# A change to a kernel

A Trainium2 kernel in raw Bass. Each change is traced through the code before it is run; then its result is given, and at the end why.

## The inputs

From the reference program:

~~~python
kernel_name = 'mk_adj_preln_d2_adj_r2_5b7474'
_drawn_inputs = setup_inputs
def setup_inputs(seed: int=0):
    np.random.seed(seed)
    _w = jnp.asarray
    def _rec_inputs():
        import jax
        import jax.numpy as jnp
        _gk = jax.random.key(seed)
        x = -0.000929 + 1 * jax.random.normal(jax.random.fold_in(_gk, 1), (4096, 128), jnp.float32)
        _w = (1.0 + jnp.arange(4096, dtype=jnp.float32)) ** (-0.5)
        _w = _w / _w.mean()
        _pij = jnp.clip(0.000976562 * _w[:, None] * _w[None, :], 0.0, 1.0)
        _a = jax.random.uniform(jax.random.fold_in(_gk, 2), (4096, 4096)) < _pij
        adj = _a.astype(jnp.int32)
        return (x, adj)
    x, adj = _rec_inputs()
    def _L0_gnn_setup():
        import jax, jax.numpy as jnp
        import numpy as np
        NEG_INF = -9000000000000000.0
        ALPHA = 0.2
        key = jax.random.key(seed)
        k1, k2, k3, k4 = jax.random.split(key, 4)
        N, F_IN, H, D = (4096, 128, 4, 32)
        h = jax.random.normal(k1, (N, F_IN), dtype=jnp.float32)
        adj = jax.random.randint(k2, (N, N), 0, 2, dtype=jnp.int32)
        W = jax.random.normal(k3, (F_IN, H * D), dtype=jnp.float32) * (1.0 / np.sqrt(F_IN))
        a = jax.random.normal(k4, (1, H, 2 * D), dtype=jnp.float32)
        return {'h': h, 'adj': adj, 'W': W, 'a': a}
    _L0_gnn_all = _L0_gnn_setup()
    _L0_gnn_in = {k: v for k, v in _L0_gnn_all.items() if k in ('W', 'a')}
    del _L0_gnn_all
    def _L1_gnn_setup():
        import jax, jax.numpy as jnp
        import numpy as np
        from jax import lax
        N = 4096
        D = 128
        CHUNK = 128
        key = jax.random.key(seed)
        k1, k2 = jax.random.split(key)
        x = jax.random.normal(k1, (N, D), dtype=jnp.float32)
        adj = jax.random.randint(k2, (N, N), 0, 2, dtype=jnp.int32)
        return {'x': x, 'adj': adj}
    _L1_gnn_all = _L1_gnn_setup()
    _L1_gnn_in = {k: v for k, v in _L1_gnn_all.items() if k in ()}
    del _L1_gnn_all
    return {'x': x, 'adj': adj, 'L0_gnn_W': _L0_gnn_in['W'], 'L0_gnn_a': _L0_gnn_in['a']}
def setup_inputs(seed=0):
    import zlib
    import numpy as np
    out = dict(_drawn_inputs(seed))
    spreads = {}
    factors = {}
    for name, (base, spread) in spreads.items():
        noise = np.random.default_rng([zlib.crc32(name.encode()), seed]).standard_normal(out[name].shape)
        drawn = base * np.exp(spread * noise) if base else spread * noise
        out[name] = jnp.asarray(drawn.astype(out[name].dtype))
    for name, factor in factors.items():
        out[name] = (out[name] * factor).astype(out[name].dtype)
    return out
~~~

## The kernel

This version passes the check below. Parts that the changes do not touch are left out, as marked.

~~~python
import itertools
from contextlib import ExitStack
import concourse.bass as bass
from concourse import mybir
F32 = mybir.dt.float32
I32 = mybir.dt.int32
I16 = mybir.dt.int16
BF16 = mybir.dt.bfloat16
F16 = mybir.dt.float16
ALU = mybir.AluOpType
ACT = mybir.ActivationFunctionType
AX = mybir.AxisListType.X
P = 128
# ... lines 14 to 23 left out
def general_path(nc, x, adj, W, a, out):
    N, D = x.shape
    H = a.shape[1]
    HD = a.shape[2] // 2
    T = N // P
# ... lines 29 to 33 left out
    with ExitStack() as top:
# ... lines 35 to 42 left out
        xs = sb("xs", [P, T, D])
# ... lines 44 to 58 left out
        def layernorm(tag, load_x):
            with ExitStack() as ctx:
# ... lines 61 to 69 left out
                def _(sp):
                    if load_x:
                        sp.dma_start(wx[:, 0:D], W).then_inc(w_in, 16)
                        sp.dma_start(abc[:, :], a.rearrange("o h k -> o (h k)").broadcast_to([P, 2 * D])).then_inc(w_in, 16)
                        sp.dma_start(xs[:, :, :], x_v).then_inc(x_in, 16)
# ... lines 75 to 84 left out
                def _(dve):
# ... lines 86 to 97 left out
                    for c in range(NC_):
                        g = slice(c * G, c * G + G)
                        ch.step(nc.vector.tensor_reduce(st[:, 0, g], xs[:, g, :], AX, ALU.add))
                        ch.step(nc.vector.tensor_scalar(st[:, 0, g], st[:, 0, g], 1.0 / D, None, ALU.mult))
                        nc.vector.tensor_tensor(hn[:, g, :], xs[:, g, :],
# ... lines 103 to 114 left out
                def _(act):
                    for c in range(NC_):
                        g = slice(c * G, c * G + G)
# ... lines 118 to 162 left out
        def dense_attention():
            with ExitStack() as ctx:
# ... lines 165 to 178 left out
                def _(dve):
                    nc.vector.memset(hp[:, :], 0.0).then_inc(tile_done, 1)
                    dve.wait_ge(tile_done, 1)
                    with dve.Fori(0, T) as t:
# ... lines 183 to 197 left out
                        xt = xs[:, bass.ds(t, 1), :].rearrange("p o d -> p (o d)")
# ... lines 199 to 207 left out
                def _(act):
                    with act.Fori(0, T) as t:
                        for h in range(H):
                            act.wait_ge(e_ready, t * H + h + 1)
                            nc.scalar.activation(u[:, :], u[:, :], ACT.Exp, bias=nmax[:, h:h + 1],
# ... lines 213 to 243 left out
        def dense_max():
            with ExitStack() as ctx:
                def sem(name):
                    return ctx.enter_context(nc.semaphore(f"g1_{name}"))
                NB = 4
                mask_in = [sem(f"mask_in{b}") for b in range(NB)]
                row_done = sem("row_done"); copied = sem("copied"); tr_done = sem("tr_done"); summed = sem("summed"); out_done = sem("out_done")
# ... lines 251 to 253 left out
                def _(sp):
# ... lines 255 to 258 left out
                    sp.wait_ge(summed, T)
# ... lines 260 to 262 left out
                def _(dve):
# ... lines 264 to 272 left out
                        nc.vector.tensor_scalar(outT[:, bass.ds(i * NB, NB)], pooled[:, 0:NB], 1.0, None, ALU.mult).then_inc(copied, NB)
                        dve.wait_ge(copied, i * NB + 2 * NB)
                    for t in range(T):
                        dve.wait_ge(tr_done, t + 1)
                        nc.vector.tensor_tensor(hn[:, t, :], ps[:, t % 4, 0:D], xs[:, t, :], ALU.add).then_inc(summed, 1)
                @block.tensor
                def _(pe):
                    pe.wait_ge(copied, N + NB)
                    for t in range(T):
                        if t >= 4:
                            pe.wait_ge(summed, t - 3)
                        nc.tensor.transpose(ps[:, t % 4, 0:P], outT[:, t * P:(t + 1) * P], ident[:, :]).then_inc(tr_done, 1)
        layernorm("ln0", True)
# ... lines 286 to 308 stand in the diff
BIG = 1e30
WORD = 2.0 ** -25
class Plan:
    def __init__(self, tiles):
        self.batches = edge_batches(tiles)
        self.units = [u for b in self.batches for u in b]
        self.n, self.nb = len(self.units), len(self.batches)
        self.unit0, self.size, self.at, self.block0, self.free_after = [], [], [], [], []
        self.off = []
        self.unit_block0 = []
        n = un = 0
        for k, batch in enumerate(self.batches):
            size = sum(u[5] for u in batch)
            self.unit0.append(un)
            un += len(batch)
            self.size.append(size)
            self.block0.append(n)
            offs = [sum(u[5] for u in batch[:j]) for j in range(len(batch))]
# ... lines 327 to 333 stand in the diff
            for k in user:
                self.at.append(at)
                at += self.size[k]
                self.free_after.append(users[i - 3][-1] if i >= 3 else -1)
        self.ring = sum(room)
        self.word_at, self.word_room = [], 0
        for k, batch in enumerate(self.batches):
            at = 0 if k == self.nb - 1 else self.word_room
            for u in batch:
                self.word_at.append(at)
                at += 8 * u[4]
            self.word_room = max(self.word_room, at)
        self.blocks = n
        self.last = [max(i for i in range(self.n) if self.units[i][0] == t) for t in range(tiles)]
        self.batch_of_unit = [k for k, b in enumerate(self.batches) for _ in b]
    def steps(self, k):
        u = self.batches[min(k, self.nb - 1)][0]
        return u[4] - 1 if flat(u) else 0
# ... lines 352 to 358 stand in the diff
    N, D = x.shape
    H = a.shape[1]
    HD = a.shape[2] // 2
    T = N // P
    WX = D + 2 * H
    C = N // BITS
    plan = Plan(T)
    RING = plan.ring
    NV, NB, NBT = plan.n, plan.blocks, plan.nb
    MAXB = max(g[5] for g in plan.units)
    NA = 6
    wh_table = nc.dram_tensor("wh_table", [N, WX], F32).ap()
    h1_table = nc.dram_tensor("h1_table", [N, D], F32).ap()
# ... lines 372 to 377 left out
    xs = sb("xsf", [P, T, D])
# ... lines 379 to 383 left out
    def edge_attention():
      with ExitStack() as ctx:
# ... lines 386 to 389 left out
        U = max(len(b) for b in plan.batches)
        XW = max(len(b) * plan.wide(k) for k, b in enumerate(plan.batches))
        SK = max(sum(u[5] for u in b) * b[0][3] for b in plan.batches)
        UK = max(len(b) * b[0][3] for b in plan.batches)
# ... lines 394 to 423 left out
        part = sbl("part", [P, max(len(b) * b[0][4] for b in plan.batches)])
        place = sbl("place", [P, max(plan.size[k] * max(1, plan.steps(k)) for k in range(plan.nb))])
# ... lines 426 to 431 left out
        E2 = sbl("E2", [P, SK * H])
        em = sbl("em", [P, UK, H])
        prod = E2[:, 0:SK]
        wsel = sbl("wsel", [P, max(len(b) * b[0][3] for b in plan.batches if 8 * b[0][4] > b[0][3])])
        mv = sbl("mv", [P, 8, H])
        mrow = sbl("mrow", [P, U, H])
        mrem = sbl("mrem", [P, U, H])
        m3 = sbl("m3", [P, 2, U, 3, H], BF16)
# ... lines 440 to 448 left out
        h1b = sbl("h1b", [P, U, D])
# ... lines 450 to 455 left out
        bias = sbl("bias", [P, T])
# ... lines 457 to 466 left out
        wh_stored, ident_ready, summed, c0_pool = sem("wh_stored"), sem("ident_ready"), sem("summed"), sem("c0_pool")
        mean_done, mean_ready, s_copied = sem("mean_done"), sem("mean_ready"), sem("s_copied")
        x_ready, off_done, r_ready, xb_ready = sem("x_ready"), sem("off_done"), sem("r_ready"), sem("xb_ready")
        mid_ready, near_ready = sem("mid_ready"), sem("near_ready")
        none_ready, dnone_ready = sem("none_ready"), sem("dnone_ready")
        sel_read, sel_done, oqt_done, oq_ready, idx_ready = sem("sel_read"), sem("sel_done"), sem("oqt_done"), sem("oq_ready"), sem("idx_ready")
        gathered = [sem(f"gathered{b}") for b in range(2)]
        e2_ready, rowe_done, max_ready, mback_done = sem("e2_ready"), sem("rowe_done"), sem("max_ready"), sem("mback_done")
        d_ready, p_ready, g_ready, agg_done = sem("d_ready"), sem("p_ready"), sem("g_ready"), sem("agg_done")
        ag_ready = sem("ag_ready")
        hp_ready, ex_ready, var1_ready, rstd1_ready = sem("hp_ready"), sem("ex_ready"), sem("var1_ready"), sem("rstd1_ready")
        h1_ready, h1_stored = sem("h1_ready"), sem("h1_stored")
        block = ctx.enter_context(nc.Block("edges0"))
        oq_n = [0]
        for k in range(NBT):
            oq_n.append(oq_n[-1] + -(-plan.size[k] // 8))
        gat_need, tot = [], [0, 0]
        for k in range(NBT):
            tot[k % 2] += 16 * plan.size[k]
            gat_need.append(tot[k % 2])
        NWH = sum(len(tile_rows(wh_table, t, t + 4)) for t in range(0, T, 4))
        POINTS = 4
        POOL_LN = T // 8 - 1
        NCONST = 1 + BITS + 8 + 1
        TAKE = [3, 4, 4, 4, 4, 4, 4, 4]
        TAKE += [T - 1 - sum(TAKE)]
        def taken(k, j):
            if k < 0:
                return plan.last[0] + 1
            part = TAKE[k] * (j + 1) // POINTS if k < len(TAKE) and (k or j >= 2) else 0
            tiles = sum(TAKE[:k]) + part
            return plan.last[min(tiles, T - 1)] + 1
        def words_done(k, j):
            return max([t for t in range(T) if plan.last[t] < taken(k, j)], default=-1)
        def words_free(k, j):
            return min(words_done(k, j) + 2, T - 1)
        assert all(taken(k, POINTS - 2) >= plan.unit0[k + 1] + len(plan.batches[k + 1]) for k in range(NBT - 1))
        @block.sync
        def _(sp):
            sp.dma_start(wx[:, 0:D], W).then_inc(w_in, 16)
            sp.dma_start(abc[:, :], a.rearrange("o h k -> o (h k)").broadcast_to([P, 2 * D])).then_inc(w_in, 16)
            def load_adj(m):
# ... lines 509 to 511 left out
                (_, rows), = tile_rows(adj, t, t + 1)
                sp.dma_start(adjt[:, m % NA, :], rows[:, 0, c:c + N // 2]).then_inc(adj_in[m % NA], 16)
            for c in range(4):
                for ts, rows in tile_rows(x, c * T // 4, (c + 1) * T // 4):
                    sp.dma_start(xs[:, ts, :], rows).then_inc(x_in[c], 16)
# ... lines 517 to 521 left out
        def _(pool):
# ... lines 523 to 549 left out
            pool.wait_ge(consts, NCONST)
            for c in range(4):
                g = slice(c * T // 4, (c + 1) * T // 4)
                pool.wait_ge(var0_ready, c + 1)
                for t in range(c * T // 4, c * T // 4 + POOL_LN):
                    last = nc.gpsimd.tensor_scalar(hn[:, t, :], xs[:, t, :], agg[:, t, 0:1], 0.0, ALU.subtract, ALU.max)
                last.then_inc(c0_pool, 1)
                nc.gpsimd.tensor_tensor(rstd[:, g], veps[:, g], half[:, g], ALU.pow).then_inc(rstd0_ready, 1)
            for g in range(1, T // 4):
                pool.wait_ge(whx_ready, 4 * g + 4)
                nc.gpsimd.tensor_tensor(whsum, whx[:, 0:4, 0:D] if g == 1 else whsum, whx[:, 4 * g:4 * g + 4, 0:D], ALU.add
                                        ).then_inc(summed, 1)
                pool.wait_ge(summed, g)
            pool.wait_ge(wh_stored, 16 * NWH)
# ... lines 564 to 570 stand in the diff
                if k < NBT:
# ... lines 572 to 577 stand in the diff
                                                bass.IndirectOffsetOnAxis(ap=idx[:, n:n + 1], axis=0)
                                                ).then_inc(gathered[k % 2], 16)
        @block.scalar
        def _(act):
            def sum_words(t):
                act.wait_ge(words_used, plan.last[t] + 1)
                nc.scalar.activation(ps[:, t % 2, :], ps[:, t % 2, :], ACT.Copy, accum_out=sums[:, t:t + 1]).then_inc(words_summed, 1)
            def wh_out(g):
                act.wait_ge(mm0_done, g + 1)
                if g % 2 == 0:
                    act.wait_ge(rstd0_ready, g // 2 + 1)
                for k in range(4):
                    t = 4 * g + k
                    w = ps[:, 2 + 2 * (g % 2) + k // 2, (k % 2) * WX:(k % 2 + 1) * WX]
                    nc.scalar.activation(whx[:, t, :], w, ACT.Copy, scale=rstd[:, t:t + 1]).then_inc(whx_ready, 1)
            def store_wh(g):
                act.wait_ge(whx_ready, 4 * g + 4)
                for ts, rows in tile_rows(wh_table, 4 * g, 4 * g + 4):
                    act.dma_start(rows, whx[:, ts, :]).then_inc(wh_stored, 16)
# ... lines 597 to 601 left out
                    nc.scalar.copy(hTb[:, 4 * (g % 2):4 * (g % 2) + 4, :], ps[:, 6 + g % 2, :].rearrange("p (k q) -> p k q", k=4)
                                   ).then_inc(hT_ready, 1)
                if g >= 1:
                    wh_out(g - 1)
                if g >= 2:
                    store_wh(g - 2)
            store_wh(T // 4 - 1)
            summed_to = -1
            def sum_words_to(last):
                nonlocal summed_to
                while summed_to < min(last, T - 1):
                    summed_to += 1
                    sum_words(summed_to)
# ... lines 615 to 622 stand in the diff
            def distances(k):
                for u in range(len(plan.batches[k])):
                    at, B = plan.off[k][u] * P, plan.batches[k][u][5]
                    act.wait_ge(mid_ready, k + 1)
                    if k:
                        act.wait_ge(r_ready, plan.unit0[k])
                    nc.scalar.activation(near[:, at:at + B * P], iota2[:, 0:B * P], ACT.Abs, bias=mid[:, u:u + 1],
                                         scale=per_n[:, u:u + 1]).then_inc(near_ready, 1)
            def one_hots(k):
                for j in range(0, plan.size[k], 8):
                    nb = min(8, plan.size[k] - j)
# ... lines 634 to 639 stand in the diff
            def exponentials(k):
                for j in plan.whole(k):
                    act.wait_ge(d_ready, j + 1)
                    bl = slice(plan.at[j], plan.at[j] + plan.size[j])
                    nc.scalar.activation(G[:, bl, D:D + H], dq[:, bl, :], ACT.Exp).then_inc(p_ready, 1)
# ... lines 645 to 670 stand in the diff
                diagonals(k - 2)
                if k < NBT:
                    distances(k)
                sum_words_to(words_done(k, 0))
                exponentials(k - 2)
                if k < NBT:
                    one_hots(k)
                sum_words_to(words_done(k, 1))
                if k == 1:
                    act.wait_ge(wh_stored, 16 * NWH)
                    act.wait_ge(mean_done, 1)
# ... lines 682 to 690 stand in the diff
                if t >= 2:
                    pe.wait_ge(words_summed, t - 1)
                o = ps[:, t % 2, :]
                for k in range(BITS):
                    m = 2 * t + k // 4
                    if k % 4 == 0:
                        pe.wait_ge(adj_in[m % NA], 16 * (m // NA + 1))
                    bits = adjt[:, m % NA, (k % 4) * C:(k % 4 + 1) * C].bitcast(F16).rearrange("p (c h) -> p c h", h=2)[:, :, 0]
                    nc.tensor.matmul(o, packw[:, k, :], bits, start=(k == 0), stop=False)
                nc.tensor.matmul(o, ones_b[:, :], cnum[:, :], start=False, stop=True).then_inc(packed, 1)
            def means():
                pe.wait_ge(summed, T // 4 - 1)
                for k in range(4):
                    last = nc.tensor.matmul(ps[:, 7, 0:D], avg[:, :], whsum[:, k, :], start=(k == 0), stop=(k == 3))
                last.then_inc(mean_done, 1)
# ... lines 706 to 731 left out
            pe.wait_ge(whx_ready, T)
            packs = 0
            def pack_to(last):
                nonlocal packs
                while packs < last:
                    packs += 1
                    pack(packs)
            def offsets(k):
                nu, K = len(plan.batches[k]), plan.batches[k][0][3]
                pe.wait_ge(x_ready, k + 1)
                if k:
                    pe.wait_ge(sel_read, k)
                Xk = X[:, k % 2, 0:nu * plan.wide(k)].rearrange("p (u w) -> p u w", u=nu)
# ... lines 745 to 757 stand in the diff
            def select(k):
                W_ = plan.wide(k)
                pe.wait_ge(xb_ready, k + 1)
                for u, unit in enumerate(plan.batches[k]):
                    pe.wait_ge(r_ready, plan.unit0[k] + u + 1)
                    for b in range(unit[5]):
                        o = plan.off[k][u] + b
                        for h in range(2):
                            nc.tensor.matmul(ps[:, 2, o * W_:(o + 1) * W_], Rm[:, plan.at[k] + o, :],
                                             Xb[:, h, u * W_:(u + 1) * W_], start=(h == 0), stop=False)
                        last = nc.tensor.matmul(ps[:, 2, (o + 1) * W_ - H:(o + 1) * W_], Rm[:, plan.at[k] + o, :],
                                                s3b[:, u, :], start=False, stop=True)
                last.then_inc(sel_done, 1)
# ... lines 771 to 773 left out
                    if n >= 2:
                        pe.wait_ge(oq_ready, n - 1)
                    for b in range(j, min(j + 8, plan.size[k])):
                        last = nc.tensor.transpose(ps[:, 5 - 2 * (n % 2), :].bitcast(BF16)[:, (b - j) * P:(b - j + 1) * P],
                                                   Rm[:, plan.at[k] + b, :], identb[:, :])
                    last.then_inc(oqt_done, 1)
            def scores_by_row(j):
                Kj = plan.batches[j][0][3]
                pe.wait_ge(e2_ready, j + 1)
                pe.wait_ge(oq_ready, oq_n[j + 1])
                for u, unit in enumerate(plan.batches[j]):
                    for b in range(unit[5]):
                        o = plan.off[j][u] + b
# ... lines 787 to 795 stand in the diff
                    blocks = [plan.at[j] + plan.off[j][u] + b for j in plan.whole(k)
                              for u, unit in enumerate(plan.batches[j]) if unit[0] == t for b in range(unit[5])]
                    for n, b in enumerate(blocks):
                        nc.tensor.matmul(ps[:, 6 + t % 2, 0:D + H], OQ[:, b, :], G[:, b, 0:D + H], start=(n == 0), stop=False)
                    if t == 0:
# ... lines 801 to 821 stand in the diff
            ch = Chain(dve, chain)
            step = ch.step
            V = nc.vector
            def mark(ins):
                ch.n += 1
                ins.then_inc(chain, 1)
                return ch.n
            def need(n):
                dve.wait_ge(chain, n)
            def apart(ins):
                n = mark(ins)
                yield
                need(n)
            def together(*stages):
                stages = list(stages)
                while stages:
                    stages = [st for st in stages if next(st, True) is None]
# ... lines 839 to 852 left out
            for c in range(4):
                dve.wait_ge(x_in[c], 16 * len(tile_rows(x, c * T // 4, (c + 1) * T // 4)))
                ts = range(c * T // 4, (c + 1) * T // 4)
                for t in ts:
                    n = mark(V.bn_stats(stats[:, t % 8, :], xs[:, t, :]))
# ... lines 858 to 861 left out
                g = slice(ts[0], ts[-1] + 1)
                V.tensor_scalar(veps[:, g], agg[:, g, 1], EPS, None, ALU.add).then_inc(var0_ready, 1)
                for t in ts[POOL_LN:]:
                    last = V.tensor_scalar(hn[:, t, :], xs[:, t, :], agg[:, t, 0:1], 0.0, ALU.subtract, ALU.max)
# ... lines 866 to 880 left out
            def extract(k):
                batch = plan.batches[k]
                nu, K, GR = len(batch), batch[0][3], batch[0][4]
# ... lines 884 to 929 left out
                if steps:
                    cg = part[:, 0:nu * GR].rearrange("p (u g) -> p u g", u=nu)
# ... lines 932 to 936 left out
            def rows_of_edges(k):
                batch = plan.batches[k]
                nu, K = len(batch), batch[0][3]
# ... lines 940 to 943 left out
                t0 = batch[0][0]
# ... lines 945 to 952 left out
                n = ch.n
                for h in range(3):
                    s_k = s3[:, h, t0:t0 + 1, :].broadcast_to([P, nu, H]) if batch[0][2] > 1 else s3[:, h, t0:t0 + nu, :]
                    mark(V.tensor_copy(Xh[h][:, :, own:wide] if h < 2 else s3b[:, 0:nu, :], s_k))
                need(n)
                dve.wait_ge(off_done, k + 1)
                off = ps[:, 2, 512 - nu:512]
                V.scalar_tensor_tensor(out=mid[:, 0:nu], in0=off, scalar=-2.0, in1=per_n[:, 0:nu], op0=ALU.mult, op1=ALU.mult
                                       ).then_inc(mid_ready, 1)
                n = mark(V.scalar_tensor_tensor(out=Xk[:, :, K], in0=Xk[:, :, K + 1], scalar=-0.5, in1=off, op0=ALU.mult, op1=ALU.add))
                if plan.free_after[k] >= 0:
                    dve.wait_ge(agg_done, plan.tiles(plan.free_after[k])[-1] + 1)
                yield
# ... lines 966 to 978 stand in the diff
                bl = slice(plan.block0[k], plan.block0[k] + S)
                at = slice(plan.at[k], plan.at[k] + S)
                dve.wait_ge(sel_done, k + 1)
                wide, steps = plan.wide(k), plan.steps(k)
                sel = ps[:, 2, 0:S * wide].rearrange("p (b w) -> p b w", b=S)
                n = mark(V.tensor_copy(meta[:, bl, :], sel[:, :, K:K + 3]))
                mark(V.tensor_copy(sq[:, at, :], sel[:, :, wide - H:wide]))
                yield
                need(n)
                for B, run in itertools.groupby(range(nu), lambda u: batch[u][5]):
                    run = list(run)
                    nr, b0 = len(run), plan.block0[k] + plan.off[k][run[0]]
                    ub = slice(b0, b0 + nr * B)
# ... lines 992 to 1021 left out
            def scores(k):
                K, S = plan.batches[k][0][3], plan.size[k]
                at = slice(plan.at[k], plan.at[k] + S)
# ... lines 1025 to 1027 left out
                eqk = eq[:, k % 2, 0:S * K].rearrange("p (b k o) -> p b k o", b=S, o=1).broadcast_to([P, S, K, H])
                ek = e[:, at, :].rearrange("p b (o h) -> p b o h", o=1).broadcast_to([P, S, K, H])
                V.tensor_tensor(E2[:, 0:S * K * H].rearrange("p (b k h) -> p b k h", b=S, k=K), eqk, ek, ALU.mult
                                ).then_inc(e2_ready, 1)
            def maxima(k):
                tl = plan.tiles(k)
                if tl:
                    g = slice(tl[0], tl[-1] + 1)
                    dve.wait_ge(words_summed, tl[-1] + 1)
                    V.tensor_scalar(none[:, g], sums[:, g], C * (C - 1) / 2 * WORD, None, ALU.is_le).then_inc(none_ready, 1)
                batch = plan.batches[k]
                nu, K = len(batch), batch[0][3]
                vk = valid[:, k % 3, 0:nu * K]
                yield from apart(V.tensor_scalar(vk, vk, -1.0, BIG, ALU.add, ALU.mult))
# ... lines 1042 to 1052 stand in the diff
                yield from apart(V.tensor_copy(m_[:, :, 0, :], mr))
                yield from apart(V.tensor_tensor(mm, mr, m_[:, :, 0, :], ALU.subtract))
# ... lines 1055 to 1061 stand in the diff
                    at = slice(plan.at[j], plan.at[j] + S)
                    mb_ = ps[:, 4, n0 * 12:(n0 + S) * 12].rearrange("p (b a h) -> p b h a", b=S, a=3)
                    yield from apart(V.tensor_reduce(dq[:, at, :], mb_, AX, ALU.add))
                    yield from apart(V.tensor_tensor(dq[:, at, :], e[:, at, :], dq[:, at, :], ALU.subtract))
                    V.tensor_scalar(dq[:, at, :], dq[:, at, :], 0.0, None, ALU.min).then_inc(d_ready, 1)
                    n0 += S
            def weigh(k):
                for j in plan.whole(k):
                    dve.wait_ge(p_ready, j + 1)
                    for u, unit in enumerate(plan.batches[j]):
                        at = plan.at[j] + plan.off[j][u]
                        bl = slice(at, at + unit[5])
# ... lines 1074 to 1080 stand in the diff
                tl = plan.tiles(k)
                nt = len(tl)
                g = slice(tl[0], tl[-1] + 1)
                dve.wait_ge(ag_ready, tl[-1] + 1)
                yield from apart(V.reciprocal(den[:, 0:nt, :], ag[:, 0:nt, D:D + H]))
                V.tensor_tensor(hp[:, 0:nt, :].rearrange("p t (h d) -> p t h d", h=H),
# ... lines 1087 to 1100 stand in the diff
                for t in tl:
                    n = mark(V.bn_stats(stats[:, t % 8, :], xs[:, t, :]))
                yield
                need(n)
                for t in tl:
                    n = mark(V.bn_aggr(agg[:, t, :], stats[:, t % 8, :]))
                yield
                need(n)
                V.tensor_scalar(veps[:, g], agg[:, g, 1], EPS, None, ALU.add).then_inc(var1_ready, 1)
                V.tensor_scalar(bias[:, g], agg[:, g, 0], -1.0, None, ALU.mult).then_inc(var1_ready, 1)
            def split_scores():
                dve.wait_ge(whx_ready, T)
                s_all = whx[:, :, D + H:D + 2 * H]
                E3 = E2[:, 0:T * H].rearrange("p (t h) -> p t h", h=H)
                step(V.tensor_copy(s3[:, 0, :, :], s_all))
                step(V.tensor_tensor(E3, s_all, s3[:, 0, :, :], ALU.subtract))
                step(V.tensor_copy(s3[:, 1, :, :], E3))
                V.tensor_tensor(s3[:, 2, :, :], E3, s3[:, 1, :, :], ALU.subtract).then_inc(s_copied, 1)
                dve.wait_ge(s_copied, 1)
            def when(there, stage, k):
                return [stage(k)] if there else []
            take_words(-1, POINTS - 1)
# ... lines 1123 to 1128 stand in the diff
                if k == 0:
# ... lines 1130 to 1135 stand in the diff
                take_words(k, 2)
                together(*when(0 <= k - 1 < NBT, scores, k - 1))
                take_words(k, 3)
            dve.wait_ge(words_summed, T)
            n = mark(V.tensor_scalar(none[:, :], sums[:, :], 2.0 ** 24 * WORD, None, ALU.is_ge))
            m = mark(V.tensor_scalar(sums[:, :], sums[:, :], 1.0 / (C * WORD), -(C - 1) / 2.0, ALU.mult, ALU.add))
            mark(V.tensor_reduce(totals[:, 1:2], high[:, :], AX, ALU.add))
            need(n)
            mark(V.tensor_reduce(totals[:, 2:3], none[:, :], AX, ALU.add))
            need(m)
            n = mark(V.tensor_reduce(totals[:, 0:1], sums[:, :], AX, ALU.add))
            need(n)
            step(V.tensor_scalar(totals[:, 1:2], totals[:, 1:2], 1.0 / C, None, ALU.mult))
# ... lines 1149 to 1152 left out
    def edge_max():
      with ExitStack() as ctx:
# ... lines 1155 to 1237 left out
        def _(dve):
# ... lines 1239 to 1248 left out
            for n in range(NB + 7):
# ... lines 1250 to 1264 left out
                if m in LASTB:
# ... lines 1266 to 1269 left out
                    if F > 1:
                        if r == 0:
                            last = V.tensor_copy(pl[:, 0, :], o)
                        else:
                            last = V.tensor_tensor(pl[:, 0, :], pl[:, 0, :], o, ALU.max)
                        last.then_inc(pool_used, 1)
                        dve.wait_ge(pool_used, i + 1)
                        if r == F - 1:
                            V.scalar_tensor_tensor(out=rows_out[:, t, :], in0=pl[:, 0, :], scalar=-1.0, in1=xs[:, t, :],
                                                   op0=ALU.add, op1=ALU.add).then_inc(out_ready, 1)
                    else:
                        V.scalar_tensor_tensor(out=rows_out[:, t, :], in0=o, scalar=-1.0, in1=xs[:, t, :],
                                               op0=ALU.add, op1=ALU.add).then_inc(pool_used, 1)
        @block.sync
# ... lines 1284 to 1290 stand in the diff
            sp.wait_ge(stored, 16 * T)
    edge_attention()
    edge_max()
def gnn_kernel(nc, x, adj, W, a, out):
    with ExitStack() as kept:
        missed = kept.enter_context(nc.sbuf_tensor("missed", [P, 4], F32))
        with ExitStack() as top:
            edge_path(nc, x, adj, W, a, out, top, missed)
        gap = nc.values_load(missed[0:1, 3:4].bitcast(I32), min_val=0, max_val=1 << 24)
        with nc.If(gap > 0):
            general_path(nc, x, adj, W, a, out)
_INS = ['x', 'adj', 'L0_gnn_W', 'L0_gnn_a']
_OUTS = [((4096, 128), 'float32')]
def kernel(**inputs):
# ... lines 1305 to 1314 left out
    for i, (shape, dtype) in enumerate(_OUTS):
# ... lines 1316 to 1321 left out
~~~

## The check

Each version is built for the chip and then run in the instruction-level simulator with its race detector on. The run must end, and the outputs must be finite and agree with the reference within bounds. A version can fail by a data race, a semaphore race, a deadlock, NaN or inf, wrong values, a read of memory that it has not written, or a refusal by the build. The simulator fills memory that was never written with NaN and refuses most reads of bytes that still belong to an earlier tile.

## Change 1, to the kernel above

~~~diff
--- before.py
+++ after.py
@@ -286,23 +286,24 @@
         dense_attention()
         layernorm("ln1", False)
         dense_max()
-ROW_GROUPS = [(0, 4, False), (4, 10, True), (10, 32, True)]
+HUB = 3
+ROW_GROUPS = [(0, 3, P, False), (3, 4, 0, False), (4, 10, 4 * P, True), (10, 32, 10 * P, True)]
 def tile_rows(table, t0, t1):
     pieces = []
-    for a, b, strided in ROW_GROUPS:
+    for a, b, row, strided in ROW_GROUPS:
         lo, hi = max(a, t0), min(b, t1)
         if lo < hi:
-            rows = table[a * P:b * P, :].rearrange("(p g) d -> p g d" if strided else "(g p) d -> p g d", p=P)
+            rows = table[row:row + (b - a) * P, :].rearrange("(p g) d -> p g d" if strided else "(g p) d -> p g d", p=P)
             pieces.append((slice(lo, hi), rows[:, lo - a:hi - a, :]))
     return pieces
 def edge_batches(tiles):
-    blocks = {1: 11, 2: 8, 3: 7}
+    blocks = {0: 11, 1: 8, 2: 7}
     def unit(t):
         b = blocks.get(t, 5 if t < 10 else 3)
-        return (t, 0, 1, 24 if t < 4 else 16, 8 if t < 4 else 4 if t < 10 else 2, b)
-    hubs = [(0, r, 8, 32, 4, 3) for r in range(8)]
-    cuts = [1, 2, 4, 7, 10, 16, 22, 28, tiles]
-    return [hubs[0:4], hubs[4:8]] + [[unit(t) for t in range(a, b)] for a, b in zip(cuts, cuts[1:])]
+        return (t, 0, 1, 24 if t < HUB else 16, 8 if t < HUB else 4 if t < 10 else 2, b)
+    hubs = [(HUB, r, 8, 32, 4, 3) for r in range(8)]
+    cuts = [4, 7, 10, 16, 22, 28, tiles]
+    return [[unit(0)], [unit(1), unit(2)], hubs[0:4], hubs[4:8]] + [[unit(t) for t in range(a, b)] for a, b in zip(cuts, cuts[1:])]
 def flat(unit):
     return unit[2] == 1 and unit[3] == 8 * unit[4]
 BITS = 8
@@ -327,7 +328,8 @@
             self.off.append(offs)
             self.unit_block0 += [n + o for o in offs]
             n += size
-        users = [[0, 1]] + [[k] for k in range(2, self.nb)]
+        self.hub = next(k for k, b in enumerate(self.batches) if b[0][2] > 1)
+        users = [self.whole(k) for k in range(self.nb) if self.whole(k)]
         room = [max(sum(self.size[k] for k in u) for u in users[s::3]) for s in range(3)]
         for i, user in enumerate(users):
             at = sum(room[:i % 3])
@@ -352,7 +354,11 @@
     def wide(self, k):
         return self.batches[min(k, self.nb - 1)][0][3] + 7 + self.steps(k)
     def whole(self, k):
-        return [] if k == 0 or not 0 <= k < self.nb else [0, 1] if k == 1 else [k]
+        if k == self.hub or not 0 <= k < self.nb:
+            return []
+        return [k - 1, k] if k == self.hub + 1 else [k]
+    def nth(self, k):
+        return len([j for j in range(k + 1) if self.whole(j)])
     def tiles(self, k):
         return sorted({u[0] for j in self.whole(k) for u in self.batches[j]})
 def edge_path(nc, x, adj, W, a, out, top, missed):
@@ -564,7 +570,7 @@
             for k in range(NBT + 3):
                 tl = plan.tiles(k - 3)
                 if tl:
-                    pool.wait_ge(var1_ready, 2 * (k - 3))
+                    pool.wait_ge(var1_ready, 2 * plan.nth(k - 3))
                     g = slice(tl[0], tl[-1] + 1)
                     ch.step(nc.gpsimd.tensor_tensor(rstd[:, g], veps[:, g], half[:, g], ALU.pow))
                     nc.gpsimd.tensor_tensor(bias[:, g], bias[:, g], rstd[:, g], ALU.mult).then_inc(rstd1_ready, 1)
@@ -572,6 +578,8 @@
                     pool.wait_ge(idx_ready, k + 1)
                     if plan.free_after[k] >= 0:
                         pool.wait_ge(agg_done, plan.tiles(plan.free_after[k])[-1] + 1)
+                    if k == 2:
+                        pool.wait_ge(mean_done, 1)
                     for b in range(plan.size[k]):
                         n = plan.block0[k] + b
                         pool.indirect_dma_start(G[:, plan.at[k] + b, :], None, wh_table,
@@ -615,8 +623,8 @@
             def diagonals(k):
                 tl = plan.tiles(k)
                 if tl:
-                    act.wait_ge(none_ready, k)
-                    if k > 1:
+                    act.wait_ge(none_ready, plan.nth(k))
+                    if plan.nth(k) > 1:
                         act.wait_ge(agg_done, tl[0])
                 for j, t in enumerate(tl):
                     nc.scalar.activation(dnone[:, j, :], ident[:, :], ACT.Copy, scale=none[:, t:t + 1]).then_inc(dnone_ready, 1)
@@ -634,6 +642,9 @@
                     act.wait_ge(oqt_done, oq_n[k] + j // 8 + 1)
                     if k == 0 and j == 0:
                         act.wait_ge(s_copied, 1)
+                    if k == 1 and j == 0:
+                        act.wait_ge(wh_stored, 16 * NWH)
+                        act.wait_ge(summed, T // 4 - 1)
                     nc.scalar.copy(OQ[:, plan.at[k] + j:plan.at[k] + j + nb, :],
                                    ps[:, 5 - 2 * ((oq_n[k] + j // 8) % 2), :].bitcast(BF16)[:, 0:nb * P].rearrange("p (b q) -> p b q", q=P)
                                    ).then_inc(oq_ready, 1)
@@ -645,26 +656,31 @@
             def elus(k):
                 tl = plan.tiles(k)
                 if tl:
-                    act.wait_ge(hp_ready, k)
+                    act.wait_ge(hp_ready, plan.nth(k))
                     nc.scalar.activation(ex[:, 0:len(tl), :], hp[:, 0:len(tl), :], ACT.Exp).then_inc(ex_ready, 1)
             def sums_out(k):
                 for j, t in enumerate(plan.tiles(k)):
                     act.wait_ge(agg_done, t + 1)
-                    if k - 1 >= 1:
-                        act.wait_ge(hp_ready, k - 1)
+                    if plan.nth(k) > 1:
+                        act.wait_ge(hp_ready, plan.nth(k) - 1)
                     nc.scalar.copy(ag[:, j, :], ps[:, 6 + t % 2, 0:D + H]).then_inc(ag_ready, 1)
             def h1_out(f):
                 tl = plan.tiles(f)
                 if tl:
-                    act.wait_ge(rstd1_ready, f)
-                    if f >= 2:
-                        act.wait_ge(h1_stored, 16 * (f - 1))
+                    act.wait_ge(rstd1_ready, plan.nth(f))
+                    if f == NBT - 1:
+                        act.wait_ge(rowe_done, NBT)
+                        rows_h = E2[:, 0:len(tl) * D].rearrange("p (t d) -> p t d", d=D)
+                    else:
+                        rows_h = h1b[:, 0:len(tl), :]
+                        if plan.nth(f) > 1:
+                            act.wait_ge(h1_stored, 16 * (plan.nth(f) - 1))
                     for j, t in enumerate(tl):
-                        nc.scalar.activation(h1b[:, j, :], xs[:, t, :], ACT.Relu, bias=bias[:, t:t + 1],
+                        nc.scalar.activation(rows_h[:, j, :], xs[:, t, :], ACT.Relu, bias=bias[:, t:t + 1],
                                              scale=rstd[:, t:t + 1]).then_inc(h1_ready, 1)
                     act.wait_ge(h1_ready, tl[-1] + 1)
                     (_, rows), = tile_rows(h1_table, tl[0], tl[-1] + 1)
-                    act.dma_start(rows, h1b[:, 0:len(tl), :]).then_inc(h1_stored, 16)
+                    act.dma_start(rows, rows_h).then_inc(h1_stored, 16)
             sum_words_to(words_done(-1, POINTS - 1))
             for k in range(NBT + 3):
                 elus(k - 3)
@@ -682,9 +698,12 @@
                     nc.scalar.copy(mwh[:, 0:D], ps[:, 7, 0:D]).then_inc(mean_ready, 1)
                 sums_out(k - 2)
                 sum_words_to(words_done(k, 2))
-                h1_out(k - 3)
+                if k <= NBT:
+                    h1_out(k - 3)
                 sum_words_to(words_done(k, 3))
-            act.wait_ge(h1_stored, 16 * (NBT - 1))
+            h1_out(NBT - 2)
+            h1_out(NBT - 1)
+            act.wait_ge(h1_stored, 16 * plan.nth(NBT - 1))
         @block.tensor
         def _(pe):
             def pack(t):
@@ -745,13 +764,13 @@
                 nc.tensor.matmul(ps[:, 2, 512 - nu:512], tri[:, :], Xk[:, :, K + 1], start=True, stop=True).then_inc(off_done, 1)
             def max_back(k):
                 if plan.whole(k):
-                    pe.wait_ge(max_ready, k)
+                    pe.wait_ge(max_ready, plan.nth(k))
                     nblk = 0
                     for j in plan.whole(k):
                         for u, unit in enumerate(plan.batches[j]):
                             for b in range(unit[5]):
                                 last = nc.tensor.matmul(ps[:, 4, nblk * 12:nblk * 12 + 12], Rm[:, plan.at[j] + plan.off[j][u] + b, :],
-                                                        m3[:, (k + 1) % 2, u if k > 1 else 0, :, :].rearrange("p a h -> p (a h)"),
+                                                        m3[:, (k + 1) % 2, 0 if len(plan.whole(k)) > 1 else u, :, :].rearrange("p a h -> p (a h)"),
                                                         start=True, stop=True)
                                 nblk += 1
                     last.then_inc(mback_done, 1)
@@ -787,9 +806,9 @@
                         last = nc.tensor.matmul(ps[:, 4, u * Kj * H:(u + 1) * Kj * H], OQ[:, plan.at[j] + o, :],
                                                 E2[:, o * Kj * H:(o + 1) * Kj * H], start=(b == 0), stop=(b == unit[5] - 1))
                 last.then_inc(rowe_done, 1)
-            def aggregate(k):
+            def aggregate(k, part=slice(None)):
                 tl = plan.tiles(k)
-                for t in tl:
+                for t in tl[part]:
                     pe.wait_ge(g_ready, t + 1)
                     if t >= 2:
                         pe.wait_ge(ag_ready, t - 1)
@@ -801,21 +820,27 @@
                         pe.wait_ge(mean_ready, 2)
                     pe.wait_ge(dnone_ready, t + 1)
                     nc.tensor.matmul(ps[:, 6 + t % 2, 0:D + H], dnone[:, t - tl[0], :], mwh[:, :], start=False, stop=True).then_inc(agg_done, 1)
+            offsets(0)
             for k in range(NBT + 2):
-                if k < NBT:
-                    offsets(k)
                 max_back(k - 2)
                 if k < NBT:
                     select(k)
                     turn(k)
-                if k == 0:
+                if k == 1:
                     means()
                 pack_to(words_free(k, 0))
                 pack_to(words_free(k, 1))
-                aggregate(k - 2)
-                pack_to(words_free(k, 2))
-                if 0 <= k - 1 < NBT:
+                if k == NBT:
+                    aggregate(k - 2, slice(0, 3))
                     scores_by_row(k - 1)
+                    aggregate(k - 2, slice(3, None))
+                else:
+                    aggregate(k - 2)
+                    if 0 <= k - 1 < NBT:
+                        scores_by_row(k - 1)
+                pack_to(words_done(k, 3))
+                if k + 1 < NBT:
+                    offsets(k + 1)
                 pack_to(words_free(k, 3))
         @block.vector
         def _(dve):
@@ -966,13 +991,16 @@
                 need(n)
                 yield from apart(V.tensor_copy(Xh[0][:, :, 0:own], Xk[:, :, 0:own]))
                 V.tensor_tensor(Xh[1][:, :, 0:own], Xk[:, :, 0:own], Xh[0][:, :, 0:own], ALU.subtract).then_inc(xb_ready, 1)
+            def one_hot_rows(k):
+                batch = plan.batches[k]
+                nu = len(batch)
                 for us in ([range(nu)] if nu < 3 else [range(0, nu // 2), range(nu // 2, nu)]):
                     B0 = plan.off[k][us[0]]
                     B1 = plan.off[k][us[-1]] + batch[us[-1]][5]
-                    yield
                     dve.wait_ge(near_ready, plan.unit0[k] + us[-1] + 1)
                     V.tensor_scalar(Rm[:, plan.at[k] + B0:plan.at[k] + B1, :].rearrange("p b q -> p (b q)"), near[:, B0 * P:B1 * P], 1.0, None,
                                     ALU.is_lt).then_inc(r_ready, len(us))
+                    yield
             def edges(k):
                 batch = plan.batches[k]
                 nu, K, S = len(batch), batch[0][3], plan.size[k]
@@ -1042,11 +1070,12 @@
                 dve.wait_ge(rowe_done, k + 1)
                 emk = em[:, 0:nu * K, :]
                 yield from apart(V.tensor_tensor(emk, ps[:, 4, 0:nu * K * H].rearrange("p (k h) -> p k h", h=H), spread(vk, nu * K, H), ALU.add))
-                o = mv[:, 4 * k:4 * k + nu, :] if k < 2 else mrow[:, 0:nu, :]
+                strip = 4 * (k - plan.hub)
+                o = mv[:, strip:strip + nu, :] if batch[0][2] > 1 else mrow[:, 0:nu, :]
                 yield from apart(V.tensor_reduce(o, emk.rearrange("p (u k) h -> p u h k", u=nu), AX, ALU.max))
-                if k == 0:
+                if not plan.whole(k):
                     return
-                if k == 1:
+                if len(plan.whole(k)) > 1:
                     nu = 1
                     yield from apart(V.tensor_reduce(mrow[:, 0, :], mv[:, :, :].rearrange("p v h -> p h v"), AX, ALU.max))
                 mr, mm, m_ = mrow[:, 0:nu, :], mrem[:, 0:nu, :], m3[:, (k + 1) % 2, 0:nu, :, :]
@@ -1055,7 +1084,7 @@
                 yield from apart(V.tensor_copy(m_[:, :, 1, :], mm))
                 V.tensor_tensor(m_[:, :, 2, :], mm, m_[:, :, 1, :], ALU.subtract).then_inc(max_ready, 1)
             def less_max(k):
-                dve.wait_ge(mback_done, k)
+                dve.wait_ge(mback_done, plan.nth(k))
                 n0 = 0
                 for j in plan.whole(k):
                     S = plan.size[j]
@@ -1074,7 +1103,7 @@
                         g = G[:, bl, 0:D].rearrange("p b (h d) -> p b h d", h=H)
                         last = V.tensor_tensor(g, g, G[:, bl, D:D + H].rearrange("p b (h o) -> p b h o", o=1).broadcast_to(
                             [P, unit[5], H, HD]), ALU.mult)
-                        if k > 1 or (j == 1 and u == len(plan.batches[1]) - 1):
+                        if unit[2] == 1 or unit[1] == unit[2] - 1:
                             last.then_inc(g_ready, 1)
                         yield
             def finish(k):
@@ -1087,14 +1116,14 @@
                                 ag[:, 0:nt, 0:D].rearrange("p t (h d) -> p t h d", h=H),
                                 den[:, 0:nt, :].rearrange("p t (h o) -> p t h o", o=1).broadcast_to([P, nt, H, HD]),
                                 ALU.mult).then_inc(hp_ready, 1)
-                dve.wait_ge(hp_ready, k)
+                dve.wait_ge(hp_ready, plan.nth(k))
                 yield from apart(V.scalar_tensor_tensor(out=xs[:, g, :].rearrange("p t d -> p (t d)"), in0=hp[:, 0:nt, :].rearrange("p t d -> p (t d)"), scalar=0.0,
                                                         in1=xs[:, g, :].rearrange("p t d -> p (t d)"), op0=ALU.max, op1=ALU.add))
             def finish_rest(k):
                 tl = plan.tiles(k)
                 nt = len(tl)
                 g = slice(tl[0], tl[-1] + 1)
-                dve.wait_ge(ex_ready, k)
+                dve.wait_ge(ex_ready, plan.nth(k))
                 line = lambda ap: ap.rearrange("p t d -> p (t d)")
                 yield from apart(V.scalar_tensor_tensor(out=line(xs[:, g, :]), in0=line(ex[:, 0:nt, :]), scalar=1.0,
                                                         in1=line(xs[:, g, :]), op0=ALU.min, op1=ALU.add))
@@ -1123,6 +1152,13 @@
             for k in range(NBT + 3):
                 new = k < NBT
                 together(*when(new, extract, k))
+                if k > NBT:
+                    together(*when(k - 2 < NBT, maxima, k - 2))
+                    together(finish(k - 3))
+                    together(*when(k - 2 < NBT, less_max, k - 2))
+                    together(*when(k - 2 < NBT, weigh, k - 2))
+                    together(finish_rest(k - 3))
+                    continue
                 together(*when(plan.tiles(k - 3), finish, k - 3))
                 together(*when(0 <= k - 2 < NBT, maxima, k - 2))
                 take_words(k, 0)
@@ -1130,6 +1166,7 @@
                     split_scores()
                 together(*when(new, rows_of_edges, k), *when(plan.whole(k - 2), less_max, k - 2))
                 together(*when(plan.tiles(k - 3), finish_rest, k - 3))
+                together(*when(new, one_hot_rows, k))
                 take_words(k, 1)
                 together(*when(plan.whole(k - 2), weigh, k - 2))
                 together(*when(new, edges, k))
@@ -1284,7 +1321,7 @@
         def _(sp):
             for t in range(T):
                 sp.wait_ge(pool_used, plan.last[t] + 1)
-                if t == 0:
+                if t == HUB:
                     sp.wait_ge(out_ready, 1)
                 (_, rows), = tile_rows(out, t, t + 1)
                 sp.dma_start(rows[:, 0, :], rows_out[:, t, :]).then_inc(stored, 16)
~~~

### Trace

1. Hunks in order.
- `ROW_GROUPS`/`tile_rows`: rows 0..127 become tile 3 and rows 128..511 become tiles 0..2. This touches every DMA that goes through `tile_rows`: the table stores, adj, x and out.
- `edge_batches`: the order is now unit 0, units 1 and 2, two hub batches, then the rest.
- `Plan`: adds `hub` and `nth`; changes `users`, `whole`, and so `at` and `free_after`.
- Pool: waits by `nth`, and on `mean_done` at k=2.
- ACT: `nth` waits, waits in `one_hots(1)`, E2 as the source of the last h1 store, late `h1_out`.
- PE: `nth`, hub indexing of m3, `means` at k=1, offsets moved, aggregate split, pack points moved.
- DVE: `one_hot_rows` split off, hub indexing of `mv`, `g_ready` condition, tail reordered.
- Output: `out_ready` waited at `t == HUB`.

2. Do the tables stay consistent? Tile 0 is rows 128..255, with 11 blocks, as tile 1 had. Tiles 1 and 2 keep 8 and 7, and the hub keeps 8 strips of 3 blocks on rows 0..127. Capacity per row is unchanged. Batches are tiles [0], [1,2], hub, hub, [4..6], [7..9], [10..15], [16..21], [22..27], [28..31], so NBT=10 with 39 units. The single-piece unpack `(_, rows), =` in `h1_out` holds, as no whole batch crosses a group border at 3, 4 or 10. The multi-piece stores count through `NWH` and `len(tile_rows(...))`.

3. Ring. Sizes are 11, 15, 12, 12, 15, 15, 18, 18, 18, 12. `users` is [0],[1],[2,3],[4]...[9]. The rooms are max(11,15,18)=18, max(15,15,18)=18 and max(24,18,12)=24, total 60; the old plan also gives 60. Batch 0 is at 0, batch 1 at 18, and the hub at 36 and 48. `free_after`: k=4→0, 5→1, 6→3, 9→6. For k=6, DVE waits for `agg_done` 4, and PE made it in trip 5. For k=9 it needs 16, made in trip 8. No cycle.

4. Does the `taken` assert hold? `last` is 0, 1, 2, 10, 11, ... `TAKE` is 3, seven 4s, 0. taken(0,2): tiles=2, giving 3; needed 1+2=3. taken(1,2): tiles=6, giving 14; needed 7. taken(3,2): tiles=14, 22 against 14. taken(8,2): tiles=31, 39 against 39. The build accepts it. Word columns: batch 9 restarts at 0 and needs 4·16=64; tile 0 owns exactly 0..63 and was extracted at k=0.

5. Counting by `nth`: 1,2,2,3,4,...,9. `none_ready`, `max_ready`, `mback_done`, `hp_ready` and `ex_ready` get one increment per whole batch, and `var1_ready` two. `maxima(2)` returns at `if not plan.whole(k)` with no tiles, so it increments none of these. For k=3, `mv` is filled by strips 0 and 4, `nu = 1`, and PE reads m3 index 0. `d_ready` and `p_ready` remain per batch: 1, 2, then 3 and 4 at k=3. `g_ready` rises once per tile: hub strip 7 meets `unit[1] == unit[2] - 1`, so tile 3 gets value 4.

6. Can moving `offsets` deadlock? At the end of PE trip 0, `offsets(1)` waits `x_ready` 2, which extract(1) gives after `take_words(0,3)`. That take needs pack 3, and `pack_to(words_done(0,3))` with value 3 stands before `offsets(1)`. pack(3) needs `words_summed` 2; ACT reaches it at `sum_words_to(words_done(0,2))`, after one_hots(0), whose transposes PE issued earlier. Trip 1: words_done are 4,5,6,7. Packs to 7 need tiles 0..5 summed, which needs `take_words(1,1)` and one_hots(1). DVE then runs edges(1), take (1,2) and scores(0); PE answers with scores_by_row(0), and only then blocks on offsets(2). A middle trip has the same spacing: done(k,2) ≤ free(k,1). The removed `pack_to(words_free(k, 2))` is thus not required before scores.

7. Bank 2: `offsets(k+1)` with start=True follows select(k). Could it overtake DVE's reading of sel? `pe.wait_ge(sel_read, k)` in its body, called with k+1, waits for the reader of batch k; the increment itself is in a left-out line. Widths: batch 1 uses 15·31=465 columns plus 2, a hub 12·39=468 plus 4, under 512. As the Trainium skill says on PSUM, a first matmul clears the bits of its whole bank region, not data; select(k)'s groups have already ended, so nothing accumulates into cleared bits.

8. Bank 4: max_back(k-2), then scores_by_row(k-1). The latter waits `e2_ready` k, which DVE issues after less_max(k-2) has read bank 4 with its `need`. In trip 4 max_back(2) is empty, but maxima(2) reads the scores before scores(3). Closed by `pe.wait_ge(e2_ready, j + 1)`.

9. `means` at k=1 writes bank 7. Tile 1 also uses bank 7, in trip 3; tile 0 in trip 2 waits `mean_ready` 2, after ACT's copy. The inputs: which buffers share bytes with whsum and whx is left out. The new waits (`mean_done` before gather 2; `wh_stored` and `summed` before one_hots(1)) fit overlap with ring places that are now used earlier. Gather 1 into G 18..32 is not ordered behind means; whether that matters rests on unseen allocations. `mean_done` needs `summed`, which Pool completes before its loop, and the PE work up to `means` in trip 1, none of which needs gather 2; ACT issues the stores behind `wh_stored` before its own loop, so neither wait cycles.

10. `one_hot_rows(k)`: it defines `batch` and `nu` itself. near is rewritten in distances(k+1) behind `r_ready`; mid is rewritten after DVE has seen `near_ready`. PE select waits r_ready per unit. The stage stands before `edges`, so `sel_done` can come.

11. Tail. Trip 10: PE aggregates tiles 22, 23, 24, needing `ag_ready` 21, 22, 23 and weigh(8); ACT's sums_out(8) needs `hp_ready` 7 from finish(7). Then scores_by_row(9), and tiles 25..27. Trip 11 on DVE: maxima(9) needs `rowe_done` 10, made in trip 10. finish(8) needs `ag_ready` 28, from ACT trip 10. less_max(9) needs max_back(9), with max_ready 9. ACT trip 11: elus(8) on hp_ready 8, then diagonals(9) on agg_done 28. Trip 12: finish(9), elus(9), finish_rest(9). ACT skips `h1_out` in trips 11 and 12, and nothing in those trips waits for h1. hp and ex are reused only after finish_rest(7), which precedes finish(8) in DVE order.

12. h1_out(9) writes E2[0:512]; E2 holds 384·4=1536. Is anyone still reading? PE's last read is closed by `act.wait_ge(rowe_done, NBT)`; DVE's prod and scores uses precede e2_ready 10. `h1_ready` must be 32 before the store. Stores 8 and 9 may fly together on one semaphore; the skill's page on DMA warns about partial sums of a shared semaphore, but the only wait afterwards is 16·9=144, the full total. h1_out(8) waits 112, all that was issued before it.

13. Output: the hub is units 3..10; `sp.wait_ge(pool_used, 11)` plus `out_ready` 1 at t=3 covers the final add, which increments only `out_ready`. Other tiles use `pool_used`. The rest of edge_max is left out, and its printed parts follow `F`, `r` and `t`.

14. Weighing: no count, wait or size in the printed lines fails. The riskiest new access is ACT's write of E2 for the last rows, closed by `act.wait_ge(rowe_done, NBT)`. What remains open is the hidden aliasing of whsum and whx with ring places 18..32, where a race would be first. The forecast is a pass.

Verdict before the run: it passes the check (chance of passing: 77 in 100).

### Result

The version passed the check. It also gave the right result on a Trainium2 chip.

## Why change 1 passed

A near version deadlocked:

~~~text
DeadlockException: Deadlock detected!
simulate(): machine quiescent with 19 timeline(s) still parked — deadlock:
  core 0 I-1500: parked on SemWait { wait: SyncWait { sync_type: semaphore, id: 133, ant_name: Some("x_ready"), wait_mode: sem_ge_imm, wait_value: Some(2), wait_reg: None }, receive_overhead_ns: 12 }
  core 0 I-294: parked on SemWait { wait: SyncWait { sync_type: semaphore, id: 145, ant_name: Some("idx_ready"), wait_mode: sem_ge_imm, wait_value: Some(2), wait_reg: None }, receive_overhead_ns: 8 }
[cut]
~~~

From that version to this one:

~~~diff
--- before.py
+++ after.py
@@ -839,4 +839,5 @@
                     if 0 <= k - 1 < NBT:
                         scores_by_row(k - 1)
+                pack_to(words_done(k, 3))
                 if k + 1 < NBT:
                     offsets(k + 1)
~~~

The risky place is the PE loop, where `offsets(k + 1)` now stands near the end of trip k, before its last `pack_to`, instead of opening the next one. It waits `x_ready` for batch k+1, which by the order of the stages comes from DVE's extract(k+1) (the increment is in a left-out line), and DVE reaches that only after `take_words(k, 3)`. PE itself packs the words that this take consumes, so every pack the take needs must stand before the wait.

In trip 0 the earlier calls, `pack_to(words_free(k, 0))` and `pack_to(words_free(k, 1))`, both stop at 2: `taken` gives 1 for j=0 and j=1, so words_done is 0 and words_free 2. At j=3 `taken` gives 11, reaching hub tile 3, so pack 3 is required. `pack_to(words_done(k, 3))` issues it before `offsets(1)`.

The near version lacks just that line. Its message shows an instruction parked on `x_ready` at 2, likely PE in `offsets(1)`, and one on `idx_ready` at 2, likely Pool in trip 1, which follows from the same stall. DVE's parked wait is not among the lines shown, and the body of `take_words` is left out. The deciding rule is from the code: PE runs its stream in order, so a wait on DVE may not precede the PE work on which DVE itself waits before it makes the awaited increment. The old order met it, since `offsets(k)` followed the previous trip's packs.

The trace in hindsight. The forecast was right. Step 6 decided it: it asked whether the moved `offsets` can deadlock, found that the take needs pack 3, and closed on the line the near version lacks. Step 9 left the bytes shared by whsum, whx and ring places open; the result shows no race there in the simulator. Step 6 relied on the left-out body of `take_words` and on the unseen `x_ready` increment, step 7 on the unseen `sel_read` increment, and step 13 on left-out parts of edge_max.

To carry over. When a wait is moved earlier in one engine's in-order stream, list the work that stream itself must still issue for the awaited increment to come, and recount it on the first trip, where counts such as `words_free(0, 1)` = 2 can fall short of the 3 required.
